# A change to a kernel

A Trainium2 kernel in raw Bass. Each change is traced through the code before it is run; then its result is given, and at the end why.

## The inputs

The reference program's inputs, by name, type and shape:

~~~text
L0_attn_x: float32 [8, 2048, 512]
L0_attn_log_A: float32 [512, 64]
L0_attn_B_param: float32 [512, 64]
L0_attn_C: float32 [512, 64]
L0_attn_D: float32 [512]
L0_ffn_ln_g: float32 [512]
L0_ffn_ln_b: float32 [512]
L0_ffn_w_qkv_l: float32 [512, 1536]
L0_ffn_w_out_l: float32 [512, 512]
L0_ffn_null_q: float32 [512]
L0_ffn_rt_q: float32 [1, 512]
L0_ffn_rt_kv: float32 [1, 512]
L0_ffn_rms_g: float32 [512]
L0_ffn_w_q_h: float32 [512, 512]
L0_ffn_w_kv_h: float32 [512, 8, 128]
L0_ffn_null_kv: float32 [2, 8, 64]
L0_ffn_w_out_h: float32 [512, 512]
~~~

## The kernel

This version passes the check below. Parts that the changes do not touch are left out, as marked.

~~~python
from contextlib import ExitStack
import numpy as np
import concourse.bass as bass
import concourse.mybir as mybir
F32 = mybir.dt.float32
I32 = mybir.dt.int32
U32 = mybir.dt.uint32
BF16 = mybir.dt.bfloat16
F32R = mybir.dt.float32r
ALU = mybir.AluOpType
ACT = mybir.ActivationFunctionType
AX_X = mybir.AxisListType.X
P = 128
BATCH, SEQ, DIM, STATE = 8, 2048, 512, 64
HEADS, DH = 8, 64
HDH = HEADS * DH
QKV = 3 * HDH
WIN = 64
PAIRS = HEADS // 2
CHUNK = P
NCH = SEQ // CHUNK
TILES = BATCH * NCH
KC = DIM // P
DT = 0.1
EPS = 1e-5
N_ITERS = 50
# ... lines 27 to 29 left out
SUB = 16
# ... lines 31 to 35 left out
    def sb(name, shape, dt=dtype):
        return ctx.enter_context(nc.sbuf_tensor(name, shape, dt))
    def ps(name, shape, dt=dtype):
        return ctx.enter_context(nc.psum_tensor(name, shape, dt))
    def sem(name):
        return ctx.enter_context(nc.semaphore(name))
# ... lines 42 to 44 left out
def wait(eng, sem, value):
    if not isinstance(value, int) or value > 0:
        eng.wait_ge(sem, value)
# ... lines 48 to 53 left out
def load_group_part(sp, x, to, done, g, chunks):
    x_v = x.rearrange("b (c p) d -> c p b d", p=P)
    for c in chunks:
        sp.dma_start(to[:, c], x_v[c, :, :, g * P:(g + 1) * P]).then_inc(done, 16)
def prepare_phase(nc, x, log_A, B_param, C, D, keep, kpad, first_group, first_in, new_sem, spent):
# ... lines 59 to 61 left out
    with ExitStack() as ctx:
        sb, ps, _ = open_tensors(nc, ctx)
        def sem(name):
            spent["prepare"].append(new_sem(name))
            return spent["prepare"][-1]
        xin = [sb(f"xin{i}", [P, tiles_per_load, DIM]) for i in range(4)]
# ... lines 68 to 102 left out
        with nc.Block() as block:
            @block.sync
            def _(sp):
                for n, a in enumerate((log_A, B_param, C)):
                    rows = a.rearrange("(h p two) n -> p h (two n)", p=P, two=2)
                    sp.dma_start(raw[:, n], rows).then_inc(par_in, 16)
# ... lines 109 to 172 left out
            def _(v):
# ... lines 174 to 178 left out
                nc.vector.tensor_scalar(abar[:, :], abar[:, :], -1.0, 1.0, ALU.mult, ALU.add).then_inc(dve, 1)
# ... lines 180 to 191 left out
                with v.Fori(0, loads // 4) as t4:
                    for i in range(4):
                        v.wait_ge(x_in[i], t4 * 16 + 16)
                        for n in range(tiles_per_load):
                            nc.vector.bn_stats(bn[:, bass.ds(t4 * 16 + i * tiles_per_load + n, 1), :],
                                               xin[i][:, n, :]).then_inc(stats_done, 1)
# ... lines 198 to 200 left out
                v.wait_ge(stats_done, TILES)
# ... lines 202 to 205 left out
                nc.vector.tensor_tensor(krow[:, :, CHUNK - 1:CHUNK], krow[:, :, CHUNK - 1:CHUNK],
                                        spread(dcol[:, :], [1, KC], [1, 1]), ALU.add).then_inc(krow_made, 1)
FINISH_STEPS = 11
def finish_stats(nc, v, chain, n, bn, mean, rstd, tmp, tmp2, sqrt_done):
# ... lines 210 to 223 left out
    nc.vector.tensor_scalar(tmp[:, :], tmp[:, :], EPS, None, ALU.add).then_inc(sqrt_done, 1)
# ... lines 225 to 230 left out
def conv_phase(nc, x, keep, kpad, x2, first_group, first_in, new_sem, spent):
    COLS = NCH * BATCH
    x2_v = x2.rearrange("b (c p) d -> c p b d", p=P)
    groups = DIM // P
    BANKS = (0, 2, 1, 3)
    with ExitStack() as ctx:
        sb, ps, _ = open_tensors(nc, ctx)
        def sem(name):
            spent["convolution"].append(new_sem(name))
            return spent["convolution"][-1]
        xg = [first_group, sb("xg1", [P, NCH, BATCH, P])]
        xn = [sb(f"xn{i}", [P, SUB, COLS]) for i in range(2)]
# ... lines 243 to 272 left out
        with nc.Block() as block:
# ... lines 274 to 299 left out
            def _(v):
                HALF = SUB // 2
                def normalise(g, sub, it, par, h):
                    src = xg[g % 2][:, :, :, columns(sub * SUB + h * HALF, HALF)].rearrange("p c b d -> p b c d")
                    dst = xn[par][:, h * HALF:(h + 1) * HALF, :]
                    nc.vector.tensor_tensor(dst.rearrange("p d (b c) -> p b c d", c=NCH), src, spread(mean[:, :], [NCH, BATCH], [1, NCH], [0, HALF]),
                                            ALU.subtract).then_inc(norm_step, 1)
                    v.wait_ge(norm_step, it * 2 + h + 1)
                    nc.vector.tensor_tensor(dst, dst, by_column(rstd), ALU.mult).then_inc(normed, 1)
                def add_y(g, sub, f):
                    at = xg[g % 2][:, :, :, columns(sub * SUB, SUB)].rearrange(
                        "p c b (q two) -> p two b c q", two=2)[:, f // 2, :, :, f % 2 * 4:f % 2 * 4 + 4]
                    nc.vector.tensor_tensor(at, ps_y[f][:, :, :].rearrange("p q (b c) -> p b c q", c=NCH), at,
                                            ALU.add).then_inc(y_added, 1)
                def scan(it, par):
# ... lines 315 to 317 left out
                    nc.vector.tensor_tensor_scan(state[par][:, :, :, :].rearrange("p q b c -> p (q b c)"),
                                                 decay_wide[:, :, :, :].rearrange("p q b c -> p (q b c)"),
                                                 ps_state[:, :, :].rearrange("p q n -> p (q n)"),
                                                 0.0, ALU.mult, ALU.add).then_inc(scanned, 1)
# ... lines 322 to 349 left out
            def _(act):
# ... lines 351 to 355 left out
                def keep_tails(it):
                    wait(act, states_summed, it * 2)
                    for h in range(2):
                        act.wait_ge(tails_turned, it * 2 + h + 1)
                        nc.scalar.activation(tail[:, 4 * h:4 * h + 4, :], ps_tail[:, 4 * h:4 * h + 4, :],
                                             ACT.Identity).then_inc(tails_made, 1)
# ... lines 362 to 366 left out
                def turn_toep(it):
                    act.wait_ge(toep_in, it * 16 + 16)
                    nc.scalar.activation(toep[it % 2][:, :, :], toep_back[:, :, ::-1], ACT.Identity).then_inc(toep_made, 1)
# ... lines 370 to 403 left out
            def _(pe):
# ... lines 405 to 425 left out
                def make_y(it, par):
                    pe.wait_ge(toep_made, it + 1)
                    pe.wait_ge(scanned, it + 1)
                    for h in range(2):
                        pair = BANKS[2 * h:2 * h + 2]
# ... lines 431 to 436 left out
                        for i in range(4):
                            for f in pair:
                                q, mine = f % 2 * 4 + i, slice(f // 2 * STATE, (f // 2 + 1) * STATE)
# ... lines 440 to 452 left out
def light_weights_phase(nc, ln_g, ln_b, w_qkv, w_out, null_q, rt_q, rt_kv, w, spent):
    with ExitStack() as ctx:
        sb, ps, sem = open_tensors(nc, ctx)
# ... lines 456 to 471 left out
        with nc.Block() as block:
# ... lines 473 to 477 left out
            def _(sp):
# ... lines 479 to 484 left out
                for row, src in ((null_row[:, :], null_q), (w["rt"][:, 0], rt_q[0]), (w["rt"][:, 1], rt_kv[0])):
                    sp.dma_start(row, bass.AP(tensor=src.tensor, offset=src.offset,
                                              ap=[[0, P], [1, DIM]])).then_inc(rest_in, 16)
# ... lines 488 to 503 left out
            def _(v):
                v.wait_ge(cols_in, 16 * 2)
                nc.vector.tensor_scalar(g_q[:, :], g_col[:, :], DH ** -0.5, None, ALU.mult).then_inc(dve, 1)
# ... lines 507 to 521 left out
                nc.vector.tensor_tensor(w["out_lo"][:, :, :], raw_o[:, :, :], w["out_hi"][:, :, :].bitcast(F32),
                                        ALU.subtract).then_inc(dve, 1)
                v.wait_ge(made, ROW)
                nc.vector.tensor_tensor(w["row"][:, :], ps_row[:, :], null_row[:, :], ALU.add).then_inc(dve, 1)
                v.wait_ge(dve, ROW_KEPT)
            @block.scalar
            def _(act):
# ... lines 529 to 537 left out
                nc.scalar.activation(w["out_hi"][:, :, :], raw_o[:, :, :], ACT.Identity).then_inc(hi_made, 1)
RING = 8
AHEAD = 8
GT = 4
# ... lines 542 to 547 left out
def light_phase(nc, x2, out, w, keep, s_all):
    x2_t = x2.rearrange("b (c p) d -> (b c) p d", p=P)
    out_t = out.rearrange("b (c p) d -> (b c) p d", p=P)
    with ExitStack() as ctx:
        sb, ps, sem = open_tensors(nc, ctx)
        xin = sb("l_xin", [P, AHEAD, DIM])
        xres = sb("l_xres", [P, 2, DIM])
        bn = sb("l_bn", [P, 2, GT, 6])
        dev = sb("l_dev", [P, GT])
        var = sb("l_var", [P, GT])
# ... lines 558 to 565 stand in the diff
        xt_lo = sb("l_xt_lo", [P, KC, RING * P], F32R)
# ... lines 567 to 578 stand in the diff
        ps_s = ps("l_ps_s", [P, 2, PAIRS, 2 * P])
        ps_a = ps("l_ps_a", [P, 512])
        ps_b = ps("l_ps_b", [P, 512])
        ps_c = ps("l_ps_c", [P, 512])
        ps_d = ps("l_ps_d", [P, 512])
# ... lines 584 to 598 stand in the diff
        def windows_of(j):
            if j == 0:
                return ((LO, MAIN), (HI, BOTH))
            if j == NCH - 1:
                return ((LO, BOTH), (HI, MAIN))
            return ((slice(0, P), BOTH),)
        def key_runs(j, win):
            at, end = j % RING * P, RING * P
            if win == 0:
                if j == 0:
                    return [(WIN, at, P)]
                if at == 0:
                    return [(0, end - WIN, WIN), (WIN, 0, P)]
                return [(0, at - WIN, WIN + P)]
# ... lines 613 to 615 left out
        def units(j):
            r = (j + 1) % GT
            if r == 0:
                return (("q", 3, (j - 7) // GT), ("k", 0, (j - 3) // GT), ("k", 1, (j - 3) // GT))
            g = (j - 3 - r) // GT
            if r == 1:
                return (("k", 2, g), ("k", 3, g), ("v", 0, g))
            if r == 2:
                return (("v", 1, g), ("v", 2, g), ("v", 3, g))
            return (("q", 0, g), ("q", 1, g), ("q", 2, g))
        def done(n):
            return min(n, TILES) if isinstance(n, int) else n
        def steps(eng, body):
            for g in range(NCH):
                body(g, g, lambda k, g=g: g - k >= 0)
# ... lines 631 to 637 stand in the diff
            def _(sp):
# ... lines 639 to 649 stand in the diff
                steps(sp, body)
                for i in range(2):
                    sp.wait_ge(res_out[i], 16 * TILES // 2)
            @block.tensor
# ... lines 654 to 664 stand in the diff
                    kind, n, group = what
                    tokens = slice(group % 2 * GROUP, (group % 2 + 1) * GROUP)
                    for k in range(KC):
                        if kind == "v":
                            mine = slice(tokens.start + n * P, tokens.start + (n + 1) * P)
                            left = xt_hi[:, k, mine], xt_lo[:, k, mine]
                            right = w["qkv_hi"][:, k, 2 * HDH:QKV], w["qkv_lo"][:, k, 2 * HDH:QKV]
                        else:
                            at = (HDH if kind == "k" else 0) + n * P
                            left = w["qkv_hi"][:, k, at:at + P], w["qkv_lo"][:, k, at:at + P]
                            right = xt_hi[:, k, tokens], xt_lo[:, k, tokens]
# ... lines 676 to 682 stand in the diff
                    wait(pe, u1_kept, done(g - 3 if (j + 1) % GT == 0 else g - 4))
                    wait(pe, u2_kept, done(g - 3))
                    wait(pe, u3_kept, done(g - 3))
                def scores(j):
                    t = (j - 7) % NCH
                    for pair in range(PAIRS):
                        for h, win in ((0, 0), (1, 1), (0, 1), (1, 0)):
                            rows = slice(h * DH, (h + 1) * DH)
                            for col, key, n in key_runs(t, win):
                                last = nc.tensor.matmul(
                                    ps_s[win * WIN:(win + 1) * WIN, h, pair, col:col + n],
                                    q_t[rows, pair, t % GT * P + win * WIN:t % GT * P + (win + 1) * WIN],
                                    k_t[rows, pair, key:key + n], start=True, stop=True)
                    last.then_inc(s_made, 1)
                def turn_main(bank, j, h, made):
                    for pair in range(PAIRS):
                        last = nc.tensor.transpose(bank[:, pair * P:(pair + 1) * P], prob[j % 2][:, h, pair, MAIN],
                                                   ident[:, :])
                    last.then_inc(made, 1)
                def turn_side(j):
                    for n in range(HEADS):
                        side, cols = prob[j % 2][:, n // PAIRS, n % PAIRS, SIDE], slice(n * WIN, (n + 1) * WIN)
                        if j != NCH - 1:
                            last = nc.tensor.matmul(ps_c[LO, cols], side, ident[:, HI], start=True, stop=True)
# ... lines 707 to 773 stand in the diff
                kind, n, group = what
                if kind == "v":
                    return val[:, (group * GT + n) % RING, :]
                if kind == "k":
                    return k_t[:, n, group % 2 * GROUP:(group % 2 + 1) * GROUP]
                return q_t[:, n, :]
            @block.scalar
            def _(act):
# ... lines 782 to 796 stand in the diff
                def keep_unit(bank, what, kept):
                    if what[0] == "v":
                        nc.scalar.activation(unit_target(what), bank[:, :], ACT.Identity).then_inc(kept, 1)
                    else:
                        nc.scalar.activation(unit_target(what), bank[:, :], ACT.Identity,
                                             bias=w["bias_" + what[0]][:, what[1]:what[1] + 1]).then_inc(kept, 1)
# ... lines 803 to 809 stand in the diff
                    for rows, cols in windows_of(t):
                        for pair in range(PAIRS):
                            last = nc.scalar.activation(
                                prob[t % 2][rows, h, pair, cols], ps_s[rows, h, pair, cols], ACT.Exp,
                                bias=neg_max[rows, t % 2, h, pair:pair + 1],
# ... lines 815 to 837 stand in the diff
                        roots((g - j) + GT * ((j + 4) // GT + 1))
                steps(act, body)
            @block.vector
            def _(v):
# ... lines 842 to 852 stand in the diff
                        nc.vector.tensor_copy(unit_target(what), bank[:, :]).then_inc(kept, 1)
                    else:
                        nc.vector.tensor_scalar(unit_target(what), bank[:, :], w["bias_" + what[0]][:, what[1]:what[1] + 1],
                                                None, ALU.add).then_inc(kept, 1)
                def tile_stats(t, j, passes):
                    wait(v, x_in[j % AHEAD], passes)
                    nc.vector.bn_stats(bn[:, j // GT % 2, j % GT, :], xin[:, j % AHEAD, :]).then_inc(bn_made, 1)
                def stat_chain(at):
                    done = 0
                    def step(ins):
                        nonlocal done
                        done += 1
                        ins.then_inc(stat_step, 1)
                        v.wait_ge(stat_step, at + done)
# ... lines 867 to 884 left out
                def divisors(first, j, at, roots_done):
# ... lines 886 to 890 left out
                    step(nc.vector.tensor_scalar(newton[:, :, :], newton[:, :, :], -0.5, 1.5, ALU.mult, ALU.add))
# ... lines 892 to 894 left out
                    nc.vector.scalar_tensor_tensor(out=keep["rms_scale"][:, one], in0=root[:, 2, :],
                                                   scalar=float(np.float32(DIM ** 0.5)), in1=root[:, 0, :],
                                                   op0=ALU.mult, op1=ALU.mult)
                    step(nc.vector.scalar_tensor_tensor(out=keep["shift2"][:, one], in0=keep["mean2"][:, one], scalar=-1.0,
                                                        in1=root[:, 0, :], op0=ALU.mult, op1=ALU.mult))
                    nc.vector.tensor_tensor(keep["shift23"][:, one], keep["shift2"][:, one], root[:, 1, :],
                                            ALU.mult).then_inc(stats_made, GT)
                STAT_STEPS = 16
                def chain_at(g, j, tiles):
                    return (g - j) * (STAT_STEPS // GT) + (j + tiles) // GT * STAT_STEPS
                def routing_dots(g, j):
# ... lines 906 to 912 stand in the diff
                        at = slice(first, first + NCH) if isinstance(g, int) else bass.ds(first, NCH)
                        wait(v, dot_step, 2 * g + 2)
                        nc.vector.tensor_copy(s_all[:, :, at], dots[:, :, :])
                for t in range(7):
                    tile_stats(t, t, 16)
                squares(0, 0, 0)
# ... lines 919 to 935 stand in the diff
                        for h in range(2):
                            for rows, cols in windows_of(t):
                                last = nc.vector.tensor_reduce(neg_max[rows, t % 2, h, :], ps_s[rows, h, :, cols], AX_X, ALU.max,
                                                               negate=True)
                            last.then_inc(max_made, 1)
# ... lines 941 to 967 stand in the diff
                    if live(-7):
                        tile_stats(g + 7, (j + 7) % NCH, (g - j) * 2 + 16 * ((j + 7) // AHEAD + 1))
                        if j % GT == 0:
                            squares(g + 4, (j + 4) % NCH, chain_at(g, j, 4))
                steps(v, body)
            @block.gpsimd
# ... lines 974 to 984 stand in the diff
                        for h in range(2):
                            mine = prob[t % 2][:, h, :, :]
                            nc.gpsimd.tensor_tensor(mine, mine, spread(inv[:, t % 2, h, :], [1, PAIRS], [0, WIN + P]),
                                                    ALU.mult).then_inc(p_normed, 1)
                steps(pool, body)
ROUTES = 2
ROWS = ROUTES * BATCH
QB, KVB = NQ // P, NKV // P
BIG_BIT = 30
def heavy_weights(nc, ctx, rms_g, w_q, w_kv, null_kv, w_out, null_q, w):
    sb, _, sem = open_tensors(nc, ctx)
    raw_q = sb("hw_raw_q", [P, KC, HDH])
    raw_kv = sb("hw_raw_kv", [P, KC, HEADS, 2, DH])
    raw_parts = sb("hw_raw_parts", [P, 2, KC, HDH])
# ... lines 999 to 1003 left out
    def on_sync(sp):
# ... lines 1005 to 1013 left out
        for row, src in ((w["null_v"][:, :], null_kv[1]), (w["null_row"][:, :], null_q)):
            sp.dma_start(row, bass.AP(tensor=src.tensor, offset=src.offset,
                                      ap=[[0, P], [1, DIM]])).then_inc(loaded, 16)
    def on_gpsimd(pool):
# ... lines 1018 to 1027 left out
        for hi, lo, raw in ((w["q_hi"], w["q_lo"], raw_q[:, :, :]), (w["k_hi"], w["k_lo"], raw_parts[:, 0]),
                            (w["v_hi"], w["v_lo"], raw_parts[:, 1])):
            nc.gpsimd.tensor_tensor(lo[:, :, :], raw, hi[:, :, :].bitcast(F32), ALU.subtract).then_inc(lo_made, 1)
        pool.wait_ge(lo_made, 3)
        nc.gpsimd.tensor_tensor(w["null_k"][DH:P, :, 0], raw_null[DH:P, :], null_hi[DH:P, :].bitcast(F32),
                                ALU.subtract).then_inc(lo_made, 1)
        pool.wait_ge(lo_made, 4)
    def on_scalar(act):
        act.wait_ge(loaded, 16 * LOADS)
        nc.scalar.activation(w["null_k"][0:DH, :, 0], raw_null[0:DH, :], ACT.Identity).then_inc(hi_made, 1)
        nc.scalar.activation(null_hi[DH:P, :], raw_null[DH:P, :], ACT.Identity).then_inc(hi_made, 1)
        act.wait_ge(scaled, 3 * KC + 1)
        nc.scalar.activation(w["q_hi"][:, :, :], raw_q[:, :, :], ACT.Identity).then_inc(hi_made, 1)
        nc.scalar.activation(w["k_hi"][:, :, :], raw_parts[:, 0], ACT.Identity).then_inc(hi_made, 1)
        nc.scalar.activation(w["v_hi"][:, :, :], raw_parts[:, 1], ACT.Identity).then_inc(hi_made, 1)
    return on_sync, on_gpsimd, on_scalar
def routing_phase(nc, s_all, keep, lists, weights):
    COLS = ROWS * NCH
    HI = max(QB, KVB)
    PARTS = 2 + 3 * 3
    with ExitStack() as ctx:
        sb, ps, sem = open_tensors(nc, ctx)
        blocks = sb("r_blocks", [P, P])
        ones = sb("r_ones", [P, P])
        before = sb("r_before", [P, P])
# ... lines 1053 to 1064 left out
        cut = sb("r_cut", [P, ROUTES], U32)
# ... lines 1066 to 1113 left out
        with nc.Block() as block:
# ... lines 1115 to 1187 left out
            def _(act):
# ... lines 1189 to 1204 left out
                def lists_of_two(r2):
                    for par in range(2):
                        row = r2 * 2 + par
                        wait(act, list_made, r2 * 2)
                        nc.scalar.activation(row_what[par][:, :, :, :],
                                             what[:, columns(row * NCH, NCH), :, :], ACT.Identity).then_inc(what_moved, 1)
                    for par in range(2):
                        row = r2 * 2 + par
                        act.wait_ge(list_made, row + 1)
                        nc.scalar.activation(listed[:, columns(row, 1), :, :].rearrange("p o w h -> p (o w h)"),
                                             ps_list[par][:, 0:PARTS * HI], ACT.Identity).then_inc(list_kept, 1)
                each(act, ROWS // 2, lists_of_two)
            @block.vector
            def _(v):
                done = 0
                def step(ins, at=None):
# ... lines 1221 to 1223 left out
                    v.wait_ge(dve, done if at is None else at + done)
                def start_step(r, at=None):
                    step(nc.vector.tensor_tensor(top[:, r:r + 1], s_max[:, r:r + 1], neg_a[:, r:r + 1], ALU.min), at)
                    nc.vector.tensor_scalar(gap[:, r, :], s_t[:, r, :], neg_a[:, r:r + 1], top[:, r:r + 1],
                                            ALU.min, ALU.subtract).then_inc(gap_made[r], 1)
# ... lines 1229 to 1232 left out
                def try_bit(r, at=None):
                    step(nc.vector.tensor_scalar(bit[:, r:r + 1], bit[:, r:r + 1], 1, None, ALU.logical_shift_right), at)
                    step(nc.vector.tensor_tensor(cand[:, r:r + 1], cut[:, r:r + 1], bit[:, r:r + 1], ALU.bitwise_or), at)
                    nc.vector.tensor_scalar(over[:, r, :], score[:, r, :], cand[:, r:r + 1].bitcast(F32), 0.0,
                                            ALU.is_ge, ALU.add, accum_out=sums[:, r:r + 1]).then_inc(counted[r], 1)
# ... lines 1238 to 1258 left out
                with v.Fori(0, N_ITERS - 2) as i:
                    at = i * ITER_STEPS + before_loop
                    done = 0
# ... lines 1262 to 1265 left out
                done = before_loop + done * (N_ITERS - 2)
                for r in range(ROUTES):
                    end_step(r, N_ITERS - 1)
                    nc.vector.tensor_scalar(gap[:, r, :], s_t[:, r, :], neg_a[:, r:r + 1], 0.0,
                                            ALU.subtract, ALU.min).then_inc(gap_made[r], 1)
# ... lines 1271 to 1276 left out
                with v.Fori(0, BIG_BIT - 1) as i:
                    at = i * BIT_STEPS + before_loop
                    done = 0
# ... lines 1280 to 1283 left out
                done = before_loop + done * (BIG_BIT - 1)
# ... lines 1285 to 1367 left out
def heavy_phase(nc, x2, out, w, keep, lists, shared):
# ... lines 1369 to 1373 left out
    KT = NKV // P
# ... lines 1375 to 1378 left out
    with ExitStack() as ctx:
        sb, ps, sem = open_tensors(nc, ctx)
# ... lines 1381 to 1387 left out
        xt_lo = [sb("h_xt_lo0", rows_shape, F32R), nc.alloc_sbuf_tensor_at("h_xt_lo1", rows_shape, F32R, offset=at_probs_t)]
# ... lines 1389 to 1391 left out
        val = sb("h_val", [P, KT, HDH])
# ... lines 1393 to 1402 left out
        res = [sb("h_res", [P, DIM]), shared]
# ... lines 1404 to 1408 left out
        res_out = [sem(f"h_res_out{i}") for i in range(2)]
        doubled = [sem(f"h_doubled{a}") for a in range(PAIRS)]
# ... lines 1411 to 1432 left out
        with nc.Block() as block:
            @block.sync
            def _(sp):
                with sp.Fori(0, BATCH) as b:
                    for a in range(PAIRS):
                        sp.wait_ge(lo_kept, b * ROWT + a + 1)
                        for odd in range(2):
                            mine, other = slice(odd * DH, odd * DH + DH), slice(DH - odd * DH, P - odd * DH)
                            for q2 in (q2_hi, q2_lo):
                                sp.dma_start(q2[other, 2 * a + odd, :].bitcast(F32),
                                             q2[mine, 2 * a + odd, :].bitcast(F32)).then_inc(doubled[a], 16)
            def scatter(pool, t):
                pool.wait_ge(res_made, t + 1)
                nc.gpsimd.indirect_dma_start(
                    out=out_rows, out_offset=bass.IndirectOffsetOnAxis(ap=entry("token", t // QB, t % QB), axis=0),
                    in_=res[t % 2][:, :], in_offset=None, compute_op=ALU.add).then_inc(res_out[t % 2], 16)
            @block.gpsimd
            def _(pool):
# ... lines 1451 to 1459 left out
                for b in range(BATCH):
                    for n in range(b * ROWT + SLOTS, min((b + 1) * ROWT + SLOTS, BATCH * ROWT)):
                        gather(n)
                    for qt in range(QB):
# ... lines 1464 to 1471 left out
                        nc.gpsimd.tensor_copy(inv_wide[:, :].rearrange("p (h d) -> p h d", h=HEADS),
                                              spread(inv[:, qt % 2, :], [1, HEADS], [0, DH])).then_inc(inv_wide_made, 1)
# ... lines 1474 to 1476 left out
                for i in range(2):
                    pool.wait_ge(res_out[i], 16 * BATCH * QB // 2)
            @block.tensor
            def _(pe):
# ... lines 1481 to 1519 left out
                def scores(b, i):
# ... lines 1521 to 1525 left out
                    for half in range(2):
                        cols, rows = slice(half * 512, half * 512 + 512), slice(qt * P, (qt + 1) * P)
# ... lines 1528 to 1540 left out
                def attend(b, pair, half):
                    qt, k = pair // PAIRS, pair % PAIRS
                    pe.wait_ge((pt_kept_dve, pt_kept_act)[half], b * STEPS + 2 * pair + 2)
                    if k == 0 and half == 0:
                        wait(pe, o_read, b * QB + qt)
                    for n in range(half * HALF, (half + 1) * HALF):
                        for odd in range(2):
                            h = 2 * k + odd
                            last = nc.tensor.matmul(ps_o[odd * DH:(odd + 1) * DH, k * P:(k + 1) * P],
                                                    val[:, n, h * DH:(h + 1) * DH], probs_t[(2 * pair + odd) % 4][:, n, :],
                                                    start=(n == 0), stop=(n == KT - 1))
                    last.then_inc(attended, 1)
# ... lines 1553 to 1620 left out
            def _(act):
# ... lines 1622 to 1633 left out
                def keep_hi(b, m, dst, cols, n):
                    act.wait_ge(projected, b * 20 + m + 1)
                    for odd in range(2):
                        mine = slice(odd * DH, odd * DH + DH)
# ... lines 1638 to 1688 left out
            def _(v):
# ... lines 1690 to 1699 left out
                def keep_lo(b, m, n):
                    v.wait_ge(hi_kept, b * ROWT + n + 1)
                    for odd in range(2):
                        mine, other = slice(odd * DH, odd * DH + DH), slice(DH - odd * DH, P - odd * DH)
# ... lines 1704 to 1800 left out
def ssm_then_routed_attention(nc, x, log_A, B_param, C, D, ln_g, ln_b, w_qkv, w_out, null_q, rt_q, rt_kv,
                              rms_g, w_q_h, w_kv_h, null_kv, w_out_h, out):
    kpad = nc.dram_tensor("taps_padded", (DIM, KPAD), F32, kind="Internal").ap()
    x2 = nc.dram_tensor("x2", (BATCH, SEQ, DIM), F32, kind="Internal").ap()
    with ExitStack() as whole:
        sb, _, _ = open_tensors(nc, whole)
# ... lines 1807 to 1816 left out
        sb, _, _ = open_tensors(nc, whole)
# ... lines 1818 to 1825 left out
            w = {"rt": sb("w_rt", [P, ROUTES, DIM]), "row": sb("w_row", [P, DIM])}
# ... lines 1827 to 1831 left out
        sb, _, _ = open_tensors(nc, whole)
# ... lines 1833 to 1855 left out
~~~

## The check

Each version is built for the chip and then run in the instruction-level simulator with its race detector on. The run must end, and the outputs must be finite and agree with the reference within bounds. A version can fail by a data race, a semaphore race, a deadlock, NaN or inf, wrong values, a read of memory that it has not written, or a refusal by the build. The simulator fills memory that was never written with NaN and refuses most reads of bytes that still belong to an earlier tile. The race detector takes semaphore waits and drains, with what follows from them, as order. Queue order serves between TensorE's matmuls and transposes, except in the row-tile case below; on another engine it does not order a compute instruction's write after an earlier compute instruction's read, whatever the distance. It also counts as data races, when nothing orders them, two engines on one PSUM bank and 32-partition quadrant, reads included; two matmuls from different row tiles of one tiling mode into one bank and quadrant; and two Pool instructions in which different Q7 cores both read or both write the same 16 partitions, the cores being counted from each operand's start partition. A wait on an engine's compute instruction covers its earlier compute instructions. Most reads of SBUF or PSUM bytes last written under another tensor's name are refused, padding included.

## Change 1, to the kernel above

~~~diff
--- before.py
+++ after.py
@@ -558,8 +558,8 @@
         square = sb("l_square", [P, 3, GT])
         root = sb("l_root", [P, 3, GT])
         newton = sb("l_newton", [P, 3, GT])
-        x2n = sb("l_x2n", [P, 2, DIM])
-        xn = sb("l_xn", [P, 2, DIM])
+        x2n = sb("l_x2n", [P, DIM])
+        xn = sb("l_xn", [P, DIM])
         dot_out = sb("l_dot_out", [P, DIM])
         dots = sb("l_dots", [P, 2, NCH])
         xt_hi = sb("l_xt_hi", [P, KC, RING * P], F32R)
@@ -567,12 +567,13 @@
         q_t = sb("l_q_t", [P, PAIRS, GROUP])
         k_t = sb("l_k_t", [P, PAIRS, RING * P])
         val = sb("l_val", [P, RING, HDH])
+        val_side = sb("l_val_side", [P, 2, HDH])
         prob = [sb(f"l_prob{i}", [P, 2, PAIRS, WIN + P]) for i in range(2)]
         neg_max = sb("l_neg_max", [P, 2, 2, PAIRS])
         total = sb("l_total", [P, 2, 2, PAIRS])
         inv = sb("l_inv", [P, 2, 2, PAIRS])
         pt_main = sb("l_pt_main", [P, 2, PAIRS, P])
-        pt_side = sb("l_pt_side", [P, 2, PAIRS, WIN])
+        pt_side = sb("l_pt_side", [P, 2, PAIRS, P])
         at_hi = sb("l_at_hi", [P, KC, P], F32R)
         at_lo = sb("l_at_lo", [P, KC, P], F32R)
         res = sb("l_res", [P, 2, DIM])
@@ -584,15 +585,16 @@
         x_in = [sem(f"l_x_in{i}") for i in range(AHEAD)]
         xres_in = [sem(f"l_xres_in{i}") for i in range(2)]
         res_out = [sem(f"l_res_out{i}") for i in range(2)]
+        side_in = [sem(f"l_side_in{i}") for i in range(2)]
         (bn_made, stat_step, square_made, root_made, stats_made, zeroed, x_normed, xt_made, xt_hi_kept, xt_kept,
          u1_made, u2_made, u3_made, u1_kept, u2_kept, u3_kept, s_made, max_made, exp_made, inv_made, dot_step,
-         p_normed, x_plus, main0_made, main1_made, side_made, before_made, main0_kept, main1_kept, side_kept, o_made, o_hi_kept, o_kept,
+         p_normed, x_plus, main0_made, main1_made, side_made, main0_kept, main1_kept, side_kept, o_made, o_hi_kept, o_kept,
          out_made, res_made) = (sem("l_" + n) for n in (
              "bn_made stat_step square_made root_made stats_made zeroed x_normed xt_made xt_hi_kept xt_kept "
              "u1_made u2_made u3_made u1_kept u2_kept u3_kept s_made max_made exp_made inv_made dot_step "
-             "p_normed x_plus main0_made main1_made side_made before_made main0_kept main1_kept side_kept o_made o_hi_kept o_kept "
+             "p_normed x_plus main0_made main1_made side_made main0_kept main1_kept side_kept o_made o_hi_kept o_kept "
              "out_made res_made").split())
-        ZEROED = 3
+        ZEROED = 5
         ident = keep["ident"]
         LO, HI = slice(0, WIN), slice(WIN, P)
         SIDE, MAIN, BOTH = slice(0, WIN), slice(WIN, WIN + P), slice(0, WIN + P)
@@ -631,7 +633,7 @@
             with eng.Fori(1, BATCH - 1) as b:
                 for j in range(NCH):
                     body(b * NCH + j, j, lambda k: True)
-            for g in range(TILES - NCH, TILES + 10):
+            for g in range(TILES - NCH, TILES + 11):
                 body(g, g % NCH, lambda k, g=g: 0 <= g - k < TILES)
         with nc.Block() as block:
             @block.sync
@@ -639,11 +641,18 @@
                 for t in range(AHEAD):
                     sp.dma_start(xin[:, t, :], x2_t[t]).then_inc(x_in[t], 16)
                 def body(g, j, live):
-                    if live(9):
-                        wait(sp, res_made, g - 8)
-                        sp.dma_start(out_t[g - 9], res[:, (j - 9) % 2, :]).then_inc(res_out[(j - 9) % 2], 16)
-                    if live(7):
-                        sp.dma_start(xres[:, (j - 7) % 2, :], x2_t[g - 7]).then_inc(xres_in[(j - 7) % 2], 16)
+                    if live(10):
+                        wait(sp, res_made, g - 9)
+                        sp.dma_start(out_t[g - 10], res[:, j % 2, :]).then_inc(res_out[j % 2], 16)
+                    if live(8):
+                        at = (j - 8) % NCH
+                        sp.dma_start(xres[:, j % 2, :], x2_t[g - 8]).then_inc(xres_in[j % 2], 16)
+                        if not live(10):
+                            wait(sp, u1_kept, g - 5)
+                            wait(sp, u2_kept, g - 4)
+                            wait(sp, u3_kept, g - 4)
+                        for keys, tile in ((LO, at if at == NCH - 1 else at + 1), (HI, at if at == 0 else at - 1)):
+                            sp.dma_start(val_side[keys, j % 2, :], val[keys, tile % RING, :]).then_inc(side_in[j % 2], 16)
                     if live(-AHEAD):
                         wait(sp, x_normed, g + 1)
                         sp.dma_start(xin[:, j % AHEAD, :], x2_t[g + AHEAD]).then_inc(x_in[j % AHEAD], 16)
@@ -654,11 +663,10 @@
             def _(pe):
                 def transpose_x(g, j):
                     wait(pe, x_normed, g + 1)
-                    wait(pe, u2_kept, done(g - 3))
-                    if isinstance(g, int) and g < 4:
+                    if isinstance(g, int) and g < 12:
                         wait(pe, xt_kept, g)
                     for k in range(KC):
-                        last = nc.tensor.transpose(ps_a[:, k * P:(k + 1) * P], xn[:, j % 2, k * P:(k + 1) * P],
+                        last = nc.tensor.transpose(ps_c[:, k * P:(k + 1) * P], xn[:, k * P:(k + 1) * P],
                                                    ident[:, :])
                     last.then_inc(xt_made, 1)
                 def unit(bank, what, made):
@@ -676,7 +684,8 @@
                         last = product(nc, bank[:, :], left, right, k == 0, k == KC - 1)
                     last.then_inc(made, 1)
                 def first_unit(g, j):
-                    wait(pe, u3_kept, done(g - 3))
+                    if isinstance(g, int) and g < 12:
+                        wait(pe, u1_kept, g - 4)
                     unit(ps_b, units(j)[0], u1_made)
                 def scores_ready(g, j):
                     wait(pe, exp_made, 2 * (g - 7))
@@ -707,67 +716,60 @@
                         if j != 0:
                             last = nc.tensor.matmul(ps_c[HI, cols], side, ident[:, LO], start=True, stop=True)
                     last.then_inc(side_made, 1)
-                def attend(g, j):
-                    def main(n, last):
-                        h, pair = n % 2, n // 2
-                        return nc.tensor.matmul(ps_d[h * DH:(h + 1) * DH, pair * P:(pair + 1) * P],
-                                                val[:, j % RING, n * DH:(n + 1) * DH], pt_main[:, h, pair, :],
-                                                start=(pair == 0), stop=last and pair == PAIRS - 1, skip_group_check=True)
-                    def beside(n, keys, tile, at, last):
-                        h, pair = n % 2, n // 2
-                        return nc.tensor.matmul(ps_d[h * DH:(h + 1) * DH, pair * P + at:pair * P + at + WIN],
-                                                val[keys, tile % RING, n * DH:(n + 1) * DH], pt_side[keys, h, pair, :],
-                                                start=False, stop=last and pair == PAIRS - 1, skip_group_check=True)
-                    last_tile = j == NCH - 1
-                    for n in range(4):
-                        done_before = main(n, False)
-                    if j != 0:
+                def attend(j):
+                    for keys, probs in ((val[:, j % RING], pt_main), (val_side[:, j % 2], pt_side)):
                         for n in range(HEADS):
-                            done_before = beside(n, HI, j - 1, 0, False)
-                    done_before.then_inc(before_made, 1)
-                    wait(pe, before_made, g - 7)
-                    for n in range(4, HEADS):
-                        last = main(n, last_tile)
-                    if not last_tile:
-                        for n in range(HEADS):
-                            last = beside(n, LO, j + 1, WIN, True)
+                            h, pair = n % 2, n // 2
+                            last = nc.tensor.matmul(ps_d[h * DH:(h + 1) * DH, pair * P:(pair + 1) * P],
+                                                    keys[:, n * DH:(n + 1) * DH], probs[:, h, pair, :],
+                                                    start=(probs is pt_main and pair == 0),
+                                                    stop=(probs is pt_side and pair == PAIRS - 1), skip_group_check=True)
                     last.then_inc(o_made, 1)
                 pe.wait_ge(zeroed, ZEROED)
                 transpose_x(0, 0)
                 def body(g, j, live):
                     if live(4):
+                        wait(pe, main0_kept, g - 8)
                         first_unit(g, j)
-                    if live(7):
-                        scores_ready(g, j)
-                    if live(9):
-                        wait(pe, o_kept, g - 8)
-                        wait(pe, side_kept, g - 8)
+                    if live(10):
+                        wait(pe, o_kept, g - 9)
+                        wait(pe, xt_kept, done(g + 1))
                         for k in range(KC):
                             last = product(nc, ps_c[:, :], (at_hi[:, k, :], at_lo[:, k, :]),
                                            (w["out_hi"][:, k, :], w["out_lo"][:, k, :]), k == 0, k == KC - 1)
                         last.then_inc(out_made, 1)
+                    if live(3):
+                        wait(pe, main1_kept, g - 8)
+                        wait(pe, xt_kept, done(g + 1))
+                        if live(7):
+                            scores_ready(g, j)
+                        unit(ps_a, units(j)[1], u2_made)
+                    elif live(7):
+                        scores_ready(g, j)
                     if live(7):
                         scores(j)
+                    if live(9):
+                        t = (j - 9) % NCH
+                        wait(pe, main0_kept, g - 8)
+                        wait(pe, main1_kept, g - 8)
+                        wait(pe, side_kept, g - 8)
+                        wait(pe, u3_kept, done(g - 3))
+                        wait(pe, side_in[(j - 9) % 2], (g - j) * 16 + 32 * ((j - 9) // 2 + 1))
+                        attend(t)
                     if live(8):
                         t = (j - 8) % NCH
                         wait(pe, p_normed, 2 * (g - 7))
-                        wait(pe, res_made, g - 8)
-                        turn_main(ps_c, t, 0, main0_made)
-                        turn_main(ps_d, t, 1, main1_made)
+                        wait(pe, res_made, g - 9)
+                        turn_side(t)
+                        wait(pe, u1_kept, done(g - 3))
+                        turn_main(ps_b, t, 0, main0_made)
+                        wait(pe, u2_kept, done(g - 2))
+                        turn_main(ps_a, t, 1, main1_made)
                     if live(3):
-                        wait(pe, xt_kept, done(g + 1))
-                        unit(ps_a, units(j)[1], u2_made)
-                    if live(8):
-                        wait(pe, main0_kept, g - 7)
-                        turn_side(t)
-                    if live(3):
-                        wait(pe, u1_kept, g - 3)
-                        unit(ps_b, units(j)[2], u3_made)
-                    if live(8):
-                        wait(pe, main1_kept, g - 7)
+                        wait(pe, o_kept, g - 8)
+                        unit(ps_d, units(j)[2], u3_made)
+                    if live(-1):
                         wait(pe, side_kept, g - 7)
-                        attend(g, t)
-                    if live(-1):
                         transpose_x(g + 1, j + 1)
                 steps(pe, body)
             def unit_target(what):
@@ -782,15 +784,15 @@
                 def layernorms(g, j, stats):
                     one = columns(g, 1)
                     wait(act, stats_made, stats)
-                    wait(act, dot_step, 2 * g - 2)
-                    nc.scalar.activation(x2n[:, j % 2, :], xin[:, j % AHEAD, :], ACT.Identity,
+                    wait(act, dot_step, 2 * g)
+                    nc.scalar.activation(x2n[:, :], xin[:, j % AHEAD, :], ACT.Identity,
                                          scale=keep["rstd2"][:, one], bias=keep["shift2"][:, one])
-                    nc.scalar.activation(xn[:, j % 2, :], xin[:, j % AHEAD, :], ACT.Identity,
+                    nc.scalar.activation(xn[:, :], xin[:, j % AHEAD, :], ACT.Identity,
                                          scale=keep["rstd23"][:, one], bias=keep["shift23"][:, one]).then_inc(x_normed, 1)
                 def keep_xt(g, j):
                     wait(act, xt_made, g + 1)
                     nc.scalar.activation(xt_hi[:, :, j % RING * P:(j % RING + 1) * P],
-                                         ps_a[:, :].rearrange("p (k t) -> p k t", k=KC), ACT.Identity).then_inc(xt_hi_kept, 1)
+                                         ps_c[:, :].rearrange("p (k t) -> p k t", k=KC), ACT.Identity).then_inc(xt_hi_kept, 1)
                 def roots(done):
                     wait(act, square_made, done)
                     nc.scalar.activation(root[:, :, :], square[:, :, :], ACT.Sqrt).then_inc(root_made, GT)
@@ -803,7 +805,6 @@
                 act.wait_ge(zeroed, ZEROED)
                 roots(GT)
                 layernorms(0, 0, GT)
-                layernorms(1, 1, GT)
                 keep_xt(0, 0)
                 def exps(g, t, h):
                     wait(act, max_made, 2 * (g - 7) + h + 1)
@@ -815,23 +816,25 @@
                                 accum_out=total[rows, t % 2, h, pair:pair + 1])
                     last.then_inc(exp_made, 1)
                 def body(g, j, live):
-                    if live(-2):
-                        layernorms(g + 2, (j + 2) % NCH, (g - j) + GT * ((j + 2) // GT + 1))
+                    if live(-1):
+                        layernorms(g + 1, (j + 1) % NCH, (g - j) + GT * ((j + 1) // GT + 1))
+                    if live(3):
+                        wait(act, u2_made, g - 2)
+                        if units(j)[1][0] == "q" and live(7):
+                            wait(act, s_made, g - 6)
+                        keep_unit(ps_a, units(j)[1], u2_kept)
+                    if live(9):
+                        wait(act, o_made, g - 8)
+                        nc.scalar.activation(at_hi[:, :, :].rearrange("p k t -> p (k t)"), ps_d[:, :],
+                                             ACT.Identity).then_inc(o_hi_kept, 1)
                     if live(7):
                         exps(g, (j - 7) % NCH, 0)
                     if live(8):
                         wait(act, main1_made, g - 7)
-                        nc.scalar.activation(pt_main[:, 1, :, :].rearrange("p a q -> p (a q)"), ps_d[:, :],
+                        nc.scalar.activation(pt_main[:, 1, :, :].rearrange("p a q -> p (a q)"), ps_a[:, :],
                                              ACT.Identity).then_inc(main1_kept, 1)
-                    if live(3):
-                        wait(act, u2_made, g - 2)
-                        keep_unit(ps_a, units(j)[1], u2_kept)
                     if live(7):
                         exps(g, (j - 7) % NCH, 1)
-                    if live(8):
-                        wait(act, o_made, g - 7)
-                        nc.scalar.activation(at_hi[:, :, :].rearrange("p k t -> p (k t)"), ps_d[:, :],
-                                             ACT.Identity).then_inc(o_hi_kept, 1)
                     if live(-1):
                         keep_xt(g + 1, j + 1)
                     if j % GT == 0 and live(-7):
@@ -842,11 +845,13 @@
                 for buf in prob:
                     nc.vector.memset(buf[:, :, :, :].rearrange("p h a n -> p (h a n)"), 0.0).then_inc(zeroed, 1)
                 nc.vector.memset(dots[:, :, :].rearrange("p r n -> p (r n)"), 0.0).then_inc(zeroed, 1)
+                nc.vector.memset(pt_side[:, :, :, :].rearrange("p h a q -> p (h a q)"), 0.0).then_inc(zeroed, 1)
+                nc.vector.memset(val_side[:, :, :].rearrange("p r n -> p (r n)"), 0.0).then_inc(zeroed, 1)
                 v.wait_ge(zeroed, ZEROED)
                 def keep_xt_lo(g, j):
                     mine = slice(j % RING * P, (j % RING + 1) * P)
                     wait(v, xt_hi_kept, g + 1)
-                    nc.vector.tensor_tensor(xt_lo[:, :, mine], ps_a[:, :].rearrange("p (k t) -> p k t", k=KC),
+                    nc.vector.tensor_tensor(xt_lo[:, :, mine], ps_c[:, :].rearrange("p (k t) -> p k t", k=KC),
                                             xt_hi[:, :, mine].bitcast(F32), ALU.subtract).then_inc(xt_kept, 1)
                 def keep_unit(bank, what, kept):
                     if what[0] == "v":
@@ -906,7 +911,7 @@
                     wait(v, x_normed, g + 1)
                     for r in range(2):
                         wait(v, dot_step, 2 * g + r)
-                        nc.vector.tensor_tensor_reduce(dot_out[:, :], x2n[:, j % 2, :], w["rt"][:, r], 1.0, 0.0,
+                        nc.vector.tensor_tensor_reduce(dot_out[:, :], x2n[:, :], w["rt"][:, r], 1.0, 0.0,
                                                        ALU.mult, ALU.add, dots[:, r, j:j + 1]).then_inc(dot_step, 1)
                     if j == NCH - 1:
                         first = g - j
@@ -919,17 +924,24 @@
                 divisors(0, 0, 0, GT)
                 keep_xt_lo(0, 0)
                 routing_dots(0, 0)
+                def keep_side(j):
+                    for rows, at, cut in ((LO, slice(WIN, P), j == NCH - 1), (HI, slice(0, WIN), j == 0)):
+                        to = pt_side[rows, :, :, at]
+                        if cut:
+                            last = nc.vector.memset(to, 0.0)
+                        else:
+                            last = nc.vector.tensor_copy(to, ps_c[rows, :].rearrange("p (h a q) -> p h a q", h=2, q=WIN))
+                    last.then_inc(side_kept, 1)
                 def body(g, j, live):
                     first_query = units(j)[0][:2] == ("q", 0)
                     if live(4) and not first_query:
                         wait(v, u1_made, g - 3)
                         keep_unit(ps_b, units(j)[0], u1_kept)
-                    if live(9):
-                        wait(v, out_made, g - 8)
-                        wait(v, x_plus, g - 8)
-                        wait(v, res_out[(j - 9) % 2], (g - j) * 8 + 16 * ((j - 9) // 2))
-                        nc.vector.tensor_tensor(res[:, (j - 9) % 2, :], ps_c[:, :], xres[:, (j - 9) % 2, :],
-                                                ALU.add).then_inc(res_made, 1)
+                    if live(10):
+                        wait(v, out_made, g - 9)
+                        wait(v, x_plus, g - 9)
+                        wait(v, res_out[j % 2], (g - j) * 8 + 16 * ((j - 10) // 2))
+                        nc.vector.tensor_tensor(res[:, j % 2, :], ps_c[:, :], xres[:, j % 2, :], ALU.add).then_inc(res_made, 1)
                     if live(7):
                         t = (j - 7) % NCH
                         wait(v, s_made, g - 6)
@@ -941,27 +953,25 @@
                     if live(4) and first_query:
                         wait(v, u1_made, g - 3)
                         keep_unit(ps_b, units(j)[0], u1_kept)
+                    if live(9):
+                        wait(v, o_hi_kept, g - 8)
+                        nc.vector.tensor_tensor(at_lo[:, :, :].rearrange("p k t -> p (k t)"), ps_d[:, :],
+                                                at_hi[:, :, :].bitcast(F32).rearrange("p k t -> p (k t)"),
+                                                ALU.subtract).then_inc(o_kept, 1)
                     if live(8):
+                        wait(v, side_made, g - 7)
+                        keep_side((j - 8) % NCH)
                         wait(v, main0_made, g - 7)
                         nc.vector.tensor_copy(pt_main[:, 0, :, :].rearrange("p a q -> p (a q)"),
-                                              ps_c[:, :]).then_inc(main0_kept, 1)
+                                              ps_b[:, :]).then_inc(main0_kept, 1)
                     if j % GT == 1 and live(-6):
                         divisors(g + 3, j + 3, chain_at(g, j, 3), (g - j) + GT * ((j + 3) // GT + 1))
-                    if live(8):
-                        wait(v, side_made, g - 7)
-                        nc.vector.tensor_copy(pt_side[:, :, :, :].rearrange("p h a q -> p (h a q)"),
-                                              ps_c[:, :]).then_inc(side_kept, 1)
                     if live(3):
                         wait(v, u3_made, g - 2)
-                        keep_unit(ps_b, units(j)[2], u3_kept)
+                        keep_unit(ps_d, units(j)[2], u3_kept)
                     if live(7):
                         wait(v, exp_made, 2 * (g - 6))
                         nc.vector.reciprocal(inv[:, t % 2], total[:, t % 2]).then_inc(inv_made, 1)
-                    if live(8):
-                        wait(v, o_hi_kept, g - 7)
-                        nc.vector.tensor_tensor(at_lo[:, :, :].rearrange("p k t -> p (k t)"), ps_d[:, :],
-                                                at_hi[:, :, :].bitcast(F32).rearrange("p k t -> p (k t)"),
-                                                ALU.subtract).then_inc(o_kept, 1)
                     if live(-1):
                         keep_xt_lo(g + 1, j + 1)
                         routing_dots(g + 1, (j + 1) % NCH)
@@ -974,11 +984,10 @@
             def _(pool):
                 pool.wait_ge(zeroed, ZEROED)
                 def body(g, j, live):
-                    if live(8):
-                        t = g - 8
-                        wait(pool, xres_in[(j - 8) % 2], (g - j) * 8 + 16 * ((j - 8) // 2 + 1))
-                        nc.gpsimd.tensor_tensor(xres[:, (j - 8) % 2, :], xres[:, (j - 8) % 2, :], w["row"][:, :],
-                                                ALU.add).then_inc(x_plus, 1)
+                    if live(9):
+                        at = (j - 9) % 2
+                        wait(pool, xres_in[at], (g - j) * 8 + 16 * ((j - 9) // 2 + 1))
+                        nc.gpsimd.tensor_tensor(xres[:, at, :], xres[:, at, :], w["row"][:, :], ALU.add).then_inc(x_plus, 1)
                     if live(7):
                         t = (j - 7) % NCH
                         wait(pool, inv_made, g - 6)
~~~

### Trace

1. Hunks in order.
 - Buffers: `x2n` and `xn` become single. `val_side` is new, and `pt_side` widens to P.
 - Semaphores: `side_in` is added and `before_made` removed. `ZEROED` goes from 3 to 5, and the tail of `steps` runs one trip longer.
 - sync: output store moves to live(10), `xres` load to live(8), plus two SBUF to SBUF copies into `val_side`.
 - PE banks: x transposes move to `ps_c`. The first unit and main-0 transpose use `ps_b`, the second unit and main-1 use `ps_a`, and attention and the third unit use `ps_d`. Side and output products stay on `ps_c`. The second unit now comes before `scores`, and attend moves to live(9).
 - act: `layernorms` runs one tile ahead; `keep_unit(ps_a…)` moves ahead of the exps, with an `s_made` wait for kind "q".
 - vector: two more memsets, `keep_side`, and the moved residual and `at_lo` work.
 - pool: `x_plus` at live(9).

2. Does zeroing count up? Two `prob`, one `dots`, one `pt_side` and one `val_side` memset make 5 = `ZEROED`. The halves of `val_side` and `pt_side` are then defined before use.

3. Is single `xn` safe? `layernorms(g+1)` in act body g overwrites what `transpose_x(g)` reads. Act passed `wait(act, xt_made, g + 1)` in `keep_xt(g)` of body g-1. For `x2n`, `wait(act, dot_step, 2 * g)` inside `layernorms(g)` means both dots of tile g-1 are done. At tile 1 the value is 2, reached by `routing_dots(0, 0)`. Both buffers hold.

4. Can the transposes and layernorms deadlock? Near its end, vector body g runs `routing_dots(g+1)`, needing `x_normed` g+2. Act gives that at the head of body g, needing `dot_step` 2g+2 from vector body g-1. No cycle there.

5. `ps_a` in the early trips: at g=4 PE writes `ps_a` again with no `u2_kept` wait, because live(7) is false. It does wait `xt_kept` ≥ 5. That comes from vector after `xt_hi_kept` 5, which act increments in body 3 after its `keep_unit(ps_a…)`. The wait covers the earlier read. At g=7 and later `scores_ready` waits `u2_kept` g-3. `ps_d` at g=4 is covered the same way by vector's order in body 3.

6. `val_side`: sync writes parity j%2 for tile g-8 in body g. The slot's last reader is attend of tile g-10, in PE body g-1. The `res_made` g-9 wait follows `out_made` g-9, which follows that attend. At g=8 and 9 there is no earlier reader, and explicit `u*_kept` waits cover `val`. The `side_in` value for tile 0 at g=9 is 0·16 + 9·16 - 9·16 + 32 = 32 with g-j=0, matching two copies of 16. Tile 2 at g=11 waits 64, also right.

7. The second unit now runs before `scores` in PE body g. What does its evacuation overwrite? `units(j)[1]` is k0 at j%4=3, k3 at 0, v2 at 1 and q1 at 2.
 - q1, g=10: act waits `s_made` g-6 = 4, so `scores` of tile 3 has finished with `q_t`. Closed by that line.
 - v2, g=13: tile 10 goes to slot 2. Attend(2) was in body 11, and the side copy of tile 2 for tile 3 was waited in PE body 12. `u2_made` of body 13 follows both.
 - k3, g=12: group (12-3-1)//4 = 2, slots 0 to 3. `scores` there is tile 5, which reaches back only to slot 4. Tile 4's `scores` is in body 11, before this unit. Safe.

8. k0 at g=11, j=11: r = 12 % 4 = 0, so `units(11)` = ("q",3,1), ("k",0,2), ("k",1,2). Act keeps unit 1 into `k_t[:, n, group % 2 * GROUP:(group % 2 + 1) * GROUP]` with n=0 and group 2. That is the lower half of the ring, tiles 0 to 3, if GROUP is GT·P = 512 (its definition is left out, but RING·P = 1024 is two groups).
 PE in the same body: `unit(ps_a, units(j)[1], u2_made)`, then `scores(j)` with t = 4. `key_runs(4, 0)` has at = 512, not 0, and returns `[(0, at - WIN, WIN + P)]`, columns 448 to 639. For pair 0 the matmul reads `k_t[rows, 0, 448:640]`. Columns 448 to 511 are the tail of tile 3, inside act's write.

9. Does anything hold act back? Its lines are `wait(act, u2_made, g - 2)` = 9, then `if units(j)[1][0] == "q" and live(7)` guarding `s_made`. The kind is "k", so no `s_made` wait. `u2_made` 9 comes from the unit ahead of `scores(11)` in PE order, and covers only earlier PE instructions. Earlier in act body 11 is `layernorms(12)`, waiting on `stats_made` and `dot_step`; neither derives from `scores(11)`. Act's last `s_made`-derived wait is `max_made` of body 10, for tile 3.
 Does PE wait for act between the two? `scores_ready` sits before the unit, with `u2_kept` ≥ 8, the previous unit. `scores(11)` has no wait inside. The two are unordered: ScalarE writes bytes that TensorE reads. In the old order the unit followed `scores`, so `u2_made` gave the order. k1 stays safe, since unit 2 follows `scores`.

10. `ps_c` in the tail: `wait(pe, side_kept, g - 7)` now sits under live(-1), false from g=127. At g=128 to 131 the `main0_kept` g-8 wait under live(4) covers `keep_side`, which vector does before it. At g=132, live(4) is false. The output product waits `o_kept` 123 and `xt_kept` 128. Vector's body 131 increments `o_kept` to 123 before `keep_side(11)` reads `ps_c`. PE's remaining waits in body 131 (`u1_kept` 128, `u2_kept` 128) do not follow that read either. The product may write bank `ps_c` during the read: a second unordered pair.

11. Other deadlock check for g=11: PE issues unit 0 and the output product, then `scores_ready` needs `u1_kept` 8. Vector keeps that unit at the head of body 11, since q3 is not `first_query`. The run therefore reaches `scores(11)`.

12. Forecast: the build should go through and the first trips are ordered. The first fault is at g=11, where act's `k_t` write and PE's `scores` read have no order on any schedule. The tail race on `ps_c` at g=132 is met later. Wrong values could follow from either, but the race detector should report first.

Verdict before the run: it fails with a data race (chance of passing: 3 in 100).

### Result

The version failed with a data race.

~~~text
RaceCondition: Single-core race (core 0)
WRITE(l_k_t) without proper synchronization with prior op READ(l_k_t) which is PE instruction #2675, but this WRITE is only synchronized with PE instructions through #2674.
Prior Instruction I-6016 :  PE Matmult out=[dt.float32@l_ps_s_set:[[2048, 64], [1, 192]]] in=[dt.float32@l_k_t_set+448:[[4096, 64], [1, 192]], dt.float32@l_q_t_set:[[2048, 64], [1, 64]]] start_tensor_calc=True stop_tensor_calc=True tile_size=(64, 64) tile_position=(0, 0) 
Current Instruction I-12149 : ACT Activation wait:S[l_u2_made]>=9 out=[dt.float32@l_k_t_set:[[4096, 128], [1, 512]]] in=[dt.float32@l_ps_a_set:[[512, 128], [1, 512]], dt.float32@w_bias_k_set:[[4, 128], [1, 1]], 1, 0] func=ActivationFunctionType.Identity  update:S[l_u2_kept]++1
~~~

## Trying a fix

Steps 8 and 9 found this: ScalarE's `l_u2_made` >= 9 stops at PE #2674, while matmul #2675 reads `l_k_t` from 448. Kind "k" needs the `s_made` wait beside its write. Step 10's `ps_c` tail slip needs `side_kept` before the output product, capped at `TILES`.

~~~diff
--- before.py
+++ after.py
@@ -734,4 +734,5 @@
                     if live(10):
                         wait(pe, o_kept, g - 9)
+                        wait(pe, side_kept, done(g - 8))
                         wait(pe, xt_kept, done(g + 1))
                         for k in range(KC):
@@ -821,5 +822,5 @@
                     if live(3):
                         wait(act, u2_made, g - 2)
-                        if units(j)[1][0] == "q" and live(7):
+                        if units(j)[1][0] != "v" and live(7):
                             wait(act, s_made, g - 6)
                         keep_unit(ps_a, units(j)[1], u2_kept)
~~~

At g=11 `s_made` >= 5 puts the `k_t` write after `scores(11)`, which has no wait between it and the unit, so no cycle arises. `side_kept` g-8 comes from vector body g-1; at g=137 `done` holds it to 128, which is reached. The order of the other bank and buffer uses checks out as printed. A further fault in left-out lines remains the main risk. Chance of passing: 88 in 100.

The patched version passed the check.

The run confirms that the patched version passes; it was not run on a chip. The patch cures both faults but adds order that is not needed. "Kind "k" needs" is too wide: k0 at `j % 4` = 3 does, save at `j` = 7, where `key_runs(0, 0)` reaches no earlier tile. Step 7 finds k3 safe at 0, though the win 1 branch of `key_runs` is left out, so k3's evacuation waits for `scores` without need. Before the tail, the transposes' `side_kept` wait already covers the output product. Neither hunk was run alone.

## Why change 1 failed

A wait on an engine's compute instruction covers that instruction and the earlier compute instructions there, not the later ones. In the kernel before, the second unit followed `scores(j)`, so `u2_made` itself put the evacuation after the scores. For `ps_c`, the rule is one order between any two engines on a bank and quadrant, reads included.

The rule that decides is the checker's; the Trainium skill's architecture page also calls unsynchronised access by two engines to one memory a real hazard. On a chip the scores could read newer keys; whether the timing would reach that is not run.

The trace in hindsight. The forecast was right. Steps 8 and 9 decided it, and both hold: the message matches them, and its 512 columns confirm the group width that step 8 assumed from a left-out definition.

Step 10's second fault, the output product into `ps_c` at g = 132 beside `keep_side(11)`, is not in this message. It recounts: `o_kept` 123 comes before that read in vector body 131. The patched version waits there for `side_kept` g - 8 = 124. That race alone was not run.

To carry over. When a producer matmul is moved ahead of other matmuls on the TensorE queue, list what its evacuation overwrites for every kind of unit in the rotation, and check that it is ordered after the readers of those bytes that are now issued after the producer, since the producer's semaphore no longer covers them.
